# A change to a kernel

A Trainium2 kernel in raw Bass. Each change is traced through the code before it is run; then its result is given, and at the end why.

## The inputs

From the reference program:

~~~python
kernel_name = 'mk_flamingo_gated_d2_seqx_r8_9032a4'
~~~

The reference program's inputs, by name, type and shape:

~~~text
x: float32 [64, 64, 256]
ctx_2048: float32 [64, 64, 256]
g_xattn: float32 [2]
g_ffn: float32 [2]
L0_xattn_Wq: float32 [64, 64]
L0_xattn_bq: float32 [64]
L0_xattn_Wk: float32 [64, 64]
L0_xattn_bk: float32 [64]
L0_xattn_Wv: float32 [64, 64]
L0_xattn_bv: float32 [64]
L0_xattn_Wo: float32 [64, 64]
L0_xattn_bo: float32 [64]
L0_ffn_gate_w: float32 [256, 8]
L0_ffn_w_gate_up: float32 [8, 256, 1024]
L0_ffn_w_down: float32 [8, 512, 256]
L0_ffn_shared_gate_up: float32 [256, 1024]
L0_ffn_shared_down: float32 [512, 256]
L1_xattn_w_input: float32 [8, 32, 32]
L1_xattn_b_input: float32 [8, 32]
L1_xattn_w_a: float32 [8, 32, 32]
L1_xattn_b_a: float32 [8, 32]
L1_xattn_a_param: float32 [256]
L1_ffn_W1: float32 [1024, 256]
L1_ffn_W2: float32 [256, 1024]
L1_ffn_W3: float32 [1024, 256]
~~~

## The kernel

This version passes the check below. Parts that the changes do not touch are left out, as marked.

~~~python
import itertools
import math
from contextlib import ExitStack
import numpy as np
import concourse.bass as bass
from concourse import mybir
F32 = mybir.dt.float32
F32R = mybir.dt.float32r
I32 = mybir.dt.int32
U32 = mybir.dt.uint32
ACT = mybir.ActivationFunctionType
ALU = mybir.AluOpType
AX_X = mybir.AxisListType.X
P = 128
BATCH, CH, D = 64, 64, 256
TILES = BATCH * CH // P
HEADS, DH = 8, 8
UNITS, UH = 4, 4
EXPERTS, FF = 8, 512
FF2 = 1024
GROUP = 512
GT = GROUP // P
GROUPS = BATCH * CH // GROUP
EPS = 1e-5
RING = 4
# ... lines 26 to 55 left out
def attention(nc, dram, x, ident, tanh_gain, first, first_sems):
# ... lines 57 to 61 left out
    with ExitStack() as ctx:
        def sb(name, shape, dt=F32):
            return ctx.enter_context(nc.sbuf_tensor(name, shape, dt))
        def ps(name, shape, dt=F32):
            return ctx.enter_context(nc.psum_tensor(name, shape, dt))
        def sem(name):
            return nc.alloc_semaphore(name)
        w_in = sb("w_in", [P, 5, P])
        w_out = sb("w_out", [P, P])
        bias = sb("bias", [P, 6])
# ... lines 72 to 82 left out
        stats = sb("stats", [P, 6])
# ... lines 84 to 87 left out
        xn = sb("xn", [P, D])
# ... lines 89 to 92 left out
        part = {a: sb(f"{a}_part", [P, 2, D], F32R) for a in "qk"}
# ... lines 94 to 153 left out
        def _(sp):
            rows = dram["x"].rearrange("(n b) c t -> (b c) n t", b=2)
# ... lines 156 to 299 left out
        def _(dve):
# ... lines 301 to 306 left out
            def stats_of(n, c, i, k):
                wait_count(dve, s["stats_done"], n + k)
                dve.wait_ge(x_loaded[(c + k) % RING], 16 * uses(c, i, k))
                nc.vector.bn_stats(stats[:], x_row(n + k)).then_inc(s["stats_raw"], 1)
                dve.wait_ge(s["stats_raw"], n + k + 1)
                wait_count(dve, s["xn_ready"], n + k)
                wait_alone(dve)
                nc.vector.bn_aggr(mean_var[:], stats[:]).then_inc(s["stats_done"], 1)
# ... lines 315 to 337 left out
            def split_max(n, c):
                dve.wait_ge(s["max_taken"], (n + 1) * STEPS)
                wait_count(dve, s["m_turned"], n)
                rows = row_max[c % 2][:].rearrange("p (j v) -> p j v", j=UH)
# ... lines 342 to 370 left out
                last.then_inc(first_sems["stats_raw"], 1)
                dve.wait_ge(first_sems["stats_raw"], 1)
# ... lines 373 to 413 left out
        def _(act):
            act.wait_ge(more_consts_in, 3 * 16)
            nc.scalar.activation(tanh_gain[:], gains[:], ACT.Tanh).then_inc(s["tanh_ready"], 1)
            def body(n, c, i):
                for p in range(STEPS):
# ... lines 419 to 441 left out
                    if p == 6 and there(n, c, -2):
                        act.wait_ge(s["y_projected"], n - 1)
                        act.wait_ge(s["y_free"], n - 1)
                        nc.scalar.activation(y_sb[:], misc[:, 0:D], ACT.Identity, bias=out_bias[:],
                                             scale=tanh_gain[:, 0:1]).then_inc(s["y_taken"], 1)
# ... lines 447 to 457 left out
        def _(pe):
# ... lines 459 to 466 left out
            def scores(c, p):
                r = (c + 1) % RING
                for at in range(2):
                    for half_ in range(2):
                        u, j = (2 * p + at) // UH, (2 * p + at) % UH
                        rows = slice(32 * j, 32 * j + 32)
                        yield (s_ps[p % 2][:, at, half_, :], q_st[r][rows, u, half_ * P:(half_ + 1) * P],
                               k_st[r][rows, u, :])
            def scores_turned(bank, c, k, t):
                r = (c + k) % RING
                for at in range(2):
                    for half_ in range(2):
                        u, j = (2 * t + at) // UH, (2 * t + at) % UH
                        rows = slice(32 * j, 32 * j + 32)
# ... lines 481 to 518 left out
            def use_values(n, c, p):
                k, t = later(p, LAG + 2)
                if there(n, c, k):
                    r, u, half_ = (c + k) % RING, t // 2, t % 2
# ... lines 523 to 616 left out
def experts(nc, dram, x, ident, tanh_gain, xs, ys, result_at, shares, attn, flow, w13, xn_all, w2_parts,
# ... lines 618 to 623 left out
    XT_RING, XN_RING = 3, 4
# ... lines 625 to 627 left out
    with ExitStack() as ctx:
        def sb(name, shape, dt=F32):
            return ctx.enter_context(nc.sbuf_tensor(name + "_moe", shape, dt))
        def ps(name, shape, dt=F32):
            return ctx.enter_context(nc.psum_tensor(name + "_moe", shape, dt))
        def sem(name):
            return nc.alloc_semaphore(name + "_moe")
# ... lines 635 to 638 left out
        stats, mean_var, var_eps, rstd, shift, half = \
# ... lines 640 to 644 left out
        ones = sb("ones", [P, P])
# ... lines 646 to 649 left out
        xn = [xn_all[:, r, :, :] for r in range(XN_RING)]
# ... lines 651 to 672 left out
        both = sb("both", [P, 2, TILES])
# ... lines 674 to 689 left out
        before = sb("before", [P, NT_PAD])
# ... lines 691 to 708 left out
        g_ps = [ps(f"g_ps{r}", [P, GROUP]) for r in range(2)]
        u_ps = [ps(f"u_ps{r}", [P, GROUP]) for r in range(2)]
        y_ps = ps("y_ps", [P, GT, D])
        t_ps = [ps(f"t_ps{r}", [P, GROUP]) for r in range(2)]
# ... lines 713 to 756 left out
        def _(sp):
# ... lines 758 to 783 left out
            def body(n, c, i):
# ... lines 785 to 792 left out
                if there(n, -1):
                    sp.wait_ge(r2["y_taken"], n)
                    rows = ys[(n - 1) * P:n * P, :] if isinstance(n, int) else ys[bass.ds((n - 1) * P, P), :]
# ... lines 796 to 800 left out
        def _(pool):
# ... lines 802 to 813 left out
            def split(p):
                if p < 6:
                    pool.wait_ge(piece_in[p % 2], 16 * (p // 2 + 1))
                else:
                    pool.wait_ge(piece_brought[p % 2], 16 * (p // 2 - 2))
                ring = p // 3 % 3
                nc.gpsimd.tensor_copy(w_all[:, ring, 0, p % 3, :], stage[p % 2][:]).then_inc(s["w_high"], 1)
                pool.wait_ge(s["w_high"], p - 2)
                nc.gpsimd.tensor_tensor(w_all[:, ring, 1, p % 3, :], stage[p % 2][:],
                                        w_all[:, ring, 0, p % 3, :].bitcast(F32), ALU.subtract).then_inc(s["w_split"], 1)
# ... lines 824 to 897 left out
        def _(act):
# ... lines 899 to 904 left out
            def norm_of(j):
# ... lines 906 to 908 left out
                for t in range(GT):
                    last = nc.scalar.activation(xn[j % XN_RING][:, t, :], x[:, GT * j + t, :], ACT.Identity,
                                                bias=shift[:, t:t + 1], scale=rstd[:, t:t + 1])
# ... lines 912 to 996 left out
        def _(dve):
            def stats_of(j):
                for t in range(GT):
                    last = nc.vector.bn_stats(stats[:, t, :], x[:, GT * j + t, :])
                last.then_inc(s["stats_raw"], 1)
                dve.wait_ge(s["stats_raw"], j + 1)
                wait_count(dve, s["eps_added"], j)
                wait_alone(dve)
                for t in range(GT):
                    last = nc.vector.bn_aggr(mean_var[:, t, :], stats[:, t, :])
                last.then_inc(s["stats_done"], 1)
# ... lines 1008 to 1103 left out
            def add(g):
                dve.wait_ge(s["down_done"], CHUNKS * (g + 1))
                rows = x[:, GT * g:GT * g + GT, :]
# ... lines 1107 to 1278 left out
            def body(n, c, i):
# ... lines 1280 to 1295 left out
                if turning(n) is not None:
                    q = turning(n)
                    part = slice(q * GROUP, (q + 1) * GROUP)
# ... lines 1299 to 1324 left out
        def _(pe):
            def turn(j):
                pe.wait_ge(s["xn_ready"], j + 1)
                wait_count(pe, s["lo_taken"], 2 * j)
                wait_count(pe, s["logits_ready"], j)
                wait_count(pe, s["rows_made"], j - 1)
                for kc in range(2):
                    for t in range(GT):
                        last = nc.tensor.transpose(t_ps[kc][:, t * P:(t + 1) * P],
                                                   xn[j % XN_RING][:, t, kc * P:(kc + 1) * P], ident[:])
                    last.then_inc(s["turned"], 1)
# ... lines 1336 to 1489 left out
def gate_and_ffn(nc, dram, x, ident, tanh_gain, ys, result_at, shares, attn, w13, w2, context,
# ... lines 1491 to 1495 left out
    with ExitStack() as ctx:
        def sb(name, shape, dt=F32):
            return ctx.enter_context(nc.sbuf_tensor(name + "_tail", shape, dt))
        def ps(name, shape, dt=F32):
            return ctx.enter_context(nc.psum_tensor(name + "_tail", shape, dt))
        def sem(name):
            return nc.alloc_semaphore(name + "_tail")
# ... lines 1503 to 1507 left out
        ones = sb("ones", [P, 1])
        half = sb("half", [P, GT])
        gate_w = sb("gate_w", [P, 2, 2, P])
        gate_hi = sb("gate_hi", [P, 2, 2, P], F32R)
        gate_lo = sb("gate_lo", [P, 2, 2, P], F32R)
        bias = sb("bias", [P, 2, 2])
        half_bias = sb("half_bias", [P, 2, 2])
        tanh_early = sb("tanh_early", [P, 2])
        a_param = sb("a_param", [P, 2])
        decay = sb("decay", [P, 2])
# ... lines 1518 to 1520 left out
        pooled = sb("pooled", [P, 2, BATCH])
        gathered = [sb(f"gathered{q}", [P, D]) for q in range(GATHERS)]
        stats, mean_var, var_eps, rstd, shift = ({k: sb(f"{name}_{k}", [P, GT, *more]) for k in ("gate", "ffn")}
                                                 for name, more in (("stats", [6]), ("mean_var", [2]), ("var_eps", []),
                                                                    ("rstd", []), ("shift", [])))
        xn = sb("xn", [P, GT, D])
        z_hi = sb("z_hi", [P, 2, GROUP], F32R)
        z_lo = sb("z_lo", [P, 2, GROUP], F32R)
        gated = sb("gated", [P, 2, GROUP])
        tanh_x = sb("tanh_x", [P, 2, GROUP])
        a = sb("a", [P, 2, GROUP])
        rest = sb("rest", [P, 2, GROUP])
        xt_hi = [sb(f"xt_hi{r}", [P, 2, GROUP], F32R) for r in range(2)]
        xt_lo = [sb(f"xt_lo{r}", [P, 2, GROUP], F32R) for r in range(2)]
        silu = [sb(f"silu{r}", [P, GROUP]) for r in range(2)]
        h_all = [sb(f"h_all{r}", [P, GROUP]) for r in range(2)]
        selected = silu[0][:].rearrange("p (n h) -> p n h", h=4)
        g_ps = [ps(f"g_ps{r}", [P, GROUP]) for r in range(2)]
        u_ps = [ps(f"u_ps{r}", [P, GROUP]) for r in range(2)]
        y_ps = ps("y_ps", [P, GT, D])
        t_ps = ps("t_ps", [P, 2, GROUP])
        pool_ps = y_ps[:, 0:2, :].rearrange("p a (h n c) -> p (a h) n c", c=8, n=TILES)
        first_ps = y_ps[:, 2, 0:2 * GT * 8].rearrange("p (h n c) -> p h n c", h=2, c=8)
        small_in, param_in, out_stored = sem("small_in"), sem("param_in"), sem("out_stored")
        context_in = {r: sem(f"context_in{r}") for r in range(CONTEXT_EARLY, GROUPS)}
        gather_in = [sem(f"gather_in{q}") for q in range(GATHERS)]
        s = {name: sem(name) for name in
             "half_set ones_set bias_ready gate_high gate_split softplus_step decay_ready "
# ... lines 1549 to 1555 stand in the diff
                 if 0 <= j < GROUPS for m in ms]
        number = {chunk: n for n, chunk in enumerate(order)}
        def wait_bank(eng, n):
            if n >= 2:
                kind, j, m = order[n - 2]
                if kind == "ffn":
                    eng.wait_ge(s["silu_done"], CHUNKS * j + m + 1)
                    eng.wait_ge(s["product_done"], CHUNKS * j + m + 1)
                else:
                    eng.wait_ge(s["tanh_made"], 4 * j + 2 * m + 2)
        def is_group(j):
            return 0 <= j < GROUPS
        block = ctx.enter_context(nc.Block())
        @block.sync
        def _(sp):
            sp.dma_start(a_param[:], dram["a_param"]).then_inc(param_in, 16)
            rows = dram["ctx_2048"][0:BATCH, :, :].rearrange("(n b) c t -> (b c) n t", b=2)
# ... lines 1573 to 1575 left out
            for r in range(CONTEXT_EARLY, GROUPS):
                sp.dma_start(context[:, GT * r:GT * r + GT, :], rows[:, GT * r:GT * r + GT, :]).then_inc(context_in[r], 16)
            rows = out.rearrange("(n b) c t -> (b c) n t", b=2)
            for g in range(GROUPS):
                sp.wait_ge(s["added"], g + 1)
                sp.dma_start(rows[:, GT * g:GT * g + GT, :], x[:, GT * g:GT * g + GT, :]).then_inc(out_stored, 16)
            sp.wait_ge(out_stored, 16 * GROUPS)
        @block.gpsimd
        def _(pool):
            def gather(j, qs=range(2 * GT)):
                if j >= 2:
                    pool.wait_ge(s["combined"], 2 * GT * (j - 1))
                for q in qs:
                    at, r = GT * j + q % GT, 2 * GT * (j % 2) + q
                    pool.indirect_dma_start(
                        out=gathered[r][:], out_offset=None, in_=ys[:, :],
                        in_offset=bass.IndirectOffsetOnAxis(ap=result_at[:, q // GT, at:at + 1], axis=0))\
                        .then_inc(gather_in[r], 16)
            def rstd_of(k, j):
                pool.wait_ge(norm[k]["stats_done"], j + 1)
                wait_count(pool, norm[k]["shifted"], j)
                wait_count(pool, norm[k]["xn_ready"], j)
                wait_alone(pool)
                nc.gpsimd.tensor_scalar(var_eps[k][:].unsqueeze(2), mean_var[k][:, :, 1:2], EPS, None, ALU.add)\
                    .then_inc(norm[k]["eps_added"], 1)
                pool.wait_ge(norm[k]["eps_added"], j + 1)
                nc.gpsimd.tensor_tensor(rstd[k][:], var_eps[k][:], half[:], ALU.pow).then_inc(norm[k]["rstd_ready"], 1)
            def square(j):
                pool.wait_ge(s["a_done"], 2 * j + 2)
                nc.gpsimd.tensor_scalar(a[:], a[:], 1.0, None, ALU.min).then_inc(s["clipped"], 1)
# ... lines 1606 to 1611 stand in the diff
                per = GROUP // CH
                for kc in range(2):
                    part = a[:, kc, :].rearrange("p (b t) -> p b t", t=CH)
                    last = nc.gpsimd.tensor_tensor(part, part, pooled[:, kc, per * j:per * j + per].unsqueeze(2)
                                                   .to_broadcast([P, per, CH]), ALU.mult)
                last.then_inc(s["scaled"], 1)
            gather(0, [GT * w + t for t in range(GT) for w in range(2)])
# ... lines 1619 to 1629 stand in the diff
            for st in range(GROUPS):
                if is_group(st + 1):
                    square(st + 1)
                if is_group(st + 2):
                    rstd_of("gate", st + 2)
                if is_group(st + 1):
                    scale(st + 1)
                if is_group(st + 3) and st + 3 >= 2:
                    gather(st + 3)
                if is_group(st + 1):
                    rstd_of("ffn", st + 1)
        @block.scalar
        def _(act):
            def norm_of(k, j):
                act.wait_ge(norm[k]["shifted"], j + 1)
# ... lines 1645 to 1651 stand in the diff
                    if j > 0:
                        act.wait_ge(s["second_done"], number["gate", j - 1, 1] + 1)
                    nc.scalar.copy(z_hi[:, kc, :], t_ps[:, kc, :])
                    wait_count(act, s["half_made"], j)
                    nc.scalar.copy(gated[:, kc, :], t_ps[:, kc, :]).then_inc(s["gate_all_taken"], 1)
            def tanhs(j, parts=range(2)):
                wait_count(act, s["y_ready"], j)
                wait_count(act, s["gated_ready"], j)
                for kc in parts:
                    n = number["gate", j, kc]
                    act.wait_ge(s["second_done"], n + 1)
                    nc.scalar.activation(a[:, kc, :], u_ps[n % 2][:], ACT.Tanh, bias=half_bias[:, kc, 1:2],
                                         scale=0.5).then_inc(s["tanh_made"], 1)
                    nc.scalar.activation(tanh_x[:, kc, :], g_ps[n % 2][:], ACT.Tanh, bias=half_bias[:, kc, 0:1],
                                         scale=0.5).then_inc(s["tanh_made"], 1)
            def decays(j):
                act.wait_ge(s["tanh_made"], 4 * j + 4)
                for kc in range(2):
                    nc.scalar.activation(a[:, kc, :], a[:, kc, :], ACT.Exp, bias=decay[:, kc:kc + 1],
                                         scale=decay[:, kc:kc + 1]).then_inc(s["a_done"], 1)
            def root(j):
                act.wait_ge(s["squared"], j + 1)
                nc.scalar.activation(rest[:], rest[:], ACT.Sqrt, bias=ones[:], scale=-1.0).then_inc(s["rooted"], 1)
            def take_ffn(j):
                for kc in range(2):
                    act.wait_ge(s["turned_ffn"], 2 * j + kc + 1)
                    if j >= 2:
                        act.wait_ge(s["second_done"], number["ffn", j - 2, CHUNKS - 1] + 1)
                    nc.scalar.copy(xt_hi[j % 2][:, kc, :], t_ps[:, kc, :]).then_inc(s["hi_taken"], 1)
            def chunk(st, m):
                n = number["ffn", st, m]
                act.wait_ge(s["first_done"], n + 1)
                wait_count(act, s["product_done"], CHUNKS * st + m - 1)
                nc.scalar.activation(silu[m % 2][:], g_ps[n % 2][:], ACT.Silu).then_inc(s["silu_done"], 1)
            def high(st, m):
                n = CHUNKS * st + m
                act.wait_ge(s["product_done"], n + 1)
                wait_count(act, s["down_done"], n + 1 - CHUNKS)
                if n == 0:
                    act.wait_ge(s["pool_made"], 1)
                nc.scalar.copy(h_hi[:, m, :], h_all[m % 2][:]).then_inc(s["hi_done"], 1)
            act.wait_ge(param_in, 16)
            act.wait_ge(s["softplus_step"], 2)
            nc.scalar.activation(u[:], magnitude[:], ACT.Exp, scale=-1.0).then_inc(s["softplus_step"], 1)
            act.wait_ge(s["softplus_step"], 6)
            nc.scalar.activation(logged[:], one_more[:], ACT.Ln).then_inc(s["softplus_step"], 1)
# ... lines 1698 to 1708 stand in the diff
            take_gate(1)
            norm_of("ffn", 0)
            tanhs(1, [0])
            take_ffn(0)
            tanhs(1, [1])
            for st in range(GROUPS):
                for m in range(CHUNKS):
                    chunk(st, m)
                    if m > 0:
                        high(st, m - 1)
                    if m == 0 and is_group(st + 1):
                        decays(st + 1)
                    if m == 2 and is_group(st + 1):
                        root(st + 1)
                    if m == 3 and is_group(st + 2):
                        norm_of("gate", st + 2)
                    if m == 4 and is_group(st + 2):
                        take_gate(st + 2)
                    if m == 6 and is_group(st + 1):
                        norm_of("ffn", st + 1)
                    if m == 7 and is_group(st + 1):
                        take_ffn(st + 1)
                high(st, CHUNKS - 1)
                if is_group(st + 2):
# ... lines 1733 to 1740 stand in the diff
                        dve.wait_ge(s["combined"], 2 * GT * j + t + 1)
                    nc.vector.scalar_tensor_tensor(out=x[:, n, :], in0=gathered[r][:], scalar=shares[:, w, n:n + 1],
                                                   in1=x[:, n, :], op0=ALU.mult, op1=ALU.add).then_inc(s["combined"], 1)
            def combine_first():
                for t in range(GT):
                    for w in range(2):
                        dve.wait_ge(gather_in[GT * w + t], 16)
                        if w == 1:
                            dve.wait_ge(s["combined"], 2 * t + 1)
                        nc.vector.scalar_tensor_tensor(out=x[:, t, :], in0=gathered[GT * w + t][:], scalar=shares[:, w, t:t + 1],
                                                       in1=x[:, t, :], op0=ALU.mult, op1=ALU.add).then_inc(s["combined"], 1)
                    dve.wait_ge(s["combined"], 2 * t + 2)
# ... lines 1753 to 1763 stand in the diff
                else:
                    dve.wait_ge(s["updated"], j + 1)
                for t in range(GT):
                    last = nc.vector.bn_stats(stats[k][:, t, :], x[:, GT * j + t, :])
                last.then_inc(norm[k]["stats_raw"], 1)
                add_stats(k, j)
            def add_stats(k, j):
                dve.wait_ge(norm[k]["stats_raw"], j + 1)
                wait_count(dve, norm[k]["eps_added"], j)
                wait_alone(dve)
                for t in range(GT):
                    last = nc.vector.bn_aggr(mean_var[k][:, t, :], stats[k][:, t, :])
                last.then_inc(norm[k]["stats_done"], 1)
            def shift_of(k, j):
                dve.wait_ge(norm[k]["rstd_ready"], j + 1)
                wait_count(dve, norm[k]["xn_ready"], j)
                nc.vector.scalar_tensor_tensor(out=shift[k][:].unsqueeze(2), in0=mean_var[k][:, :, 0:1], scalar=-1.0,
                                               in1=rstd[k][:].unsqueeze(2), op0=ALU.mult, op1=ALU.mult)\
                    .then_inc(norm[k]["shifted"], 1)
            def low_gate(j, parts=range(2)):
                for kc in parts:
                    dve.wait_ge(s["gate_all_taken"], 2 * j + kc + 1)
                    nc.vector.tensor_tensor(z_lo[:, kc, :], gated[:, kc, :], z_hi[:, kc, :].bitcast(F32), ALU.subtract)\
                        .then_inc(s["gate_lo_taken"], 1)
            def low_ffn(j):
                for kc in range(2):
                    dve.wait_ge(s["hi_taken"], 2 * j + kc + 1)
                    nc.vector.tensor_tensor(xt_lo[j % 2][:, kc, :], t_ps[:, kc, :], xt_hi[j % 2][:, kc, :].bitcast(F32),
                                            ALU.subtract).then_inc(s["lo_taken"], 1)
            def use_gate(j):
                dve.wait_ge(s["tanh_made"], 4 * j + 4)
                dve.wait_ge(s["gate_all_taken"], 2 * j + 2)
                nc.vector.scalar_tensor_tensor(out=gated[:], in0=tanh_x[:], scalar=1.0, in1=gated[:],
                                               op0=ALU.add, op1=ALU.mult).then_inc(s["gated_ready"], 1)
            def make_y(j):
                dve.wait_ge(s["rooted"], j + 1)
                dve.wait_ge(s["gated_ready"], j + 1)
                nc.vector.scalar_tensor_tensor(out=rest[:], in0=gated[:], scalar=0.5, in1=rest[:],
                                               op0=ALU.mult, op1=ALU.mult).then_inc(s["half_made"], 1)
                dve.wait_ge(s["half_made"], j + 1)
                dve.wait_ge(s["scaled"], j + 1)
                nc.vector.tensor_tensor(rest[:], rest[:], a[:], ALU.add).then_inc(s["y_ready"], 1)
            def update(j):
                dve.wait_ge(s["turned_back"], 2 * j + 2)
                rows = x[:, GT * j:GT * j + GT, :]
                nc.vector.scalar_tensor_tensor(out=rows, in0=t_ps[:].rearrange("p a (t d) -> p (a t) d", d=D),
                                               scalar=tanh_gain[:, 2:3], in1=rows, op0=ALU.mult, op1=ALU.add)\
                    .then_inc(s["updated"], 1)
# ... lines 1812 to 1824 left out
            def add(g):
                dve.wait_ge(s["down_done"], CHUNKS * (g + 1))
                rows = x[:, GT * g:GT * g + GT, :]
                nc.vector.scalar_tensor_tensor(out=rows, in0=y_ps[:], scalar=tanh_gain[:, 3:4], in1=rows,
                                               op0=ALU.mult, op1=ALU.add).then_inc(s["added"], 1)
            def softplus():
# ... lines 1831 to 1857 left out
                nc.vector.tensor_scalar(decay[:], result[:], -4.0, None, ALU.mult).then_inc(s["decay_ready"], 1)
            softplus()
            dve.wait_ge(small_in, 48)
            nc.vector.tensor_scalar(half_bias[:], bias[:], 0.5, None, ALU.mult).then_inc(s["bias_ready"], 1)
            nc.vector.tensor_copy(gate_hi[:], gate_w[:]).then_inc(s["gate_high"], 1)
            dve.wait_ge(s["gate_high"], 1)
            nc.vector.tensor_tensor(gate_lo[:], gate_w[:], gate_hi[:].bitcast(F32), ALU.subtract)\
                .then_inc(s["gate_split"], 1)
            def select_pooled(k):
                sums, first, n = (first_ps, 0, GT) if k == 0 else (pool_ps[:, :, GT:TILES, :], GT, TILES - GT)
                chosen = selected[:, 2 * 2 * first:2 * 2 * (first + n), :]
                dve.wait_ge(s["pool_made"], k + 1)
                nc.vector.tensor_tensor(chosen.rearrange("p (h m) c -> p h m c", h=2), sums.rearrange("p h n (b c) -> p h (n b) c", c=4),
                                        head_mask[:].unsqueeze(1).unsqueeze(1).to_broadcast([P, 2, 2 * n, 4]), ALU.mult)\
                    .then_inc(s["pool_selected"], 1)
                dve.wait_ge(s["pool_selected"], k + 1)
                nc.vector.tensor_reduce(pooled[:, :, 2 * first:2 * (first + n)], chosen.rearrange("p (h m) c -> p h m c", h=2), AX_X, ALU.add)\
                    .then_inc(s["pooled_ready"], 1)
# ... lines 1876 to 1890 stand in the diff
            low_gate(1, [1])
            select_pooled(1)
            low_ffn(0)
            for st in range(GROUPS):
                for m in range(CHUNKS):
                    product(st, m)
                    if m > 0:
                        low(st, m - 1)
                    if m == 0 and is_group(st + 2):
                        combine(st + 2, 0)
                    if m == 1 and is_group(st - 1):
                        add(st - 1)
                    if m == 1 and is_group(st + 2):
                        combine(st + 2, 1)
                    if m == 2 and is_group(st + 2):
                        stats_of("gate", st + 2)
                    if m == 2 and is_group(st + 1):
                        use_gate(st + 1)
                    if m == 3 and is_group(st + 2):
                        shift_of("gate", st + 2)
                    if m == 3 and is_group(st + 1):
                        make_y(st + 1)
                    if m == 4 and is_group(st + 2):
                        low_gate(st + 2)
                    if m == 5 and is_group(st + 1):
                        update(st + 1)
                        stats_of("ffn", st + 1)
                    if m == 6 and is_group(st + 1):
                        shift_of("ffn", st + 1)
                    if m == 7 and is_group(st + 1):
                        low_ffn(st + 1)
                low(st, CHUNKS - 1)
# ... lines 1923 to 1928 stand in the diff
                    if j == 1:
                        pe.wait_ge(s["updated"], 1)
                    wait_count(pe, s["lo_taken"], 2 * (j - 1))
                else:
                    pe.wait_ge(s["updated"], j + 1)
                    if j == 0:
                        pe.wait_ge(s["gate_all_taken"], 4)
                for kc in range(2):
                    for t in range(GT):
                        last = nc.tensor.transpose(t_ps[:, kc, t * P:(t + 1) * P], xn[:, t, kc * P:(kc + 1) * P], ident[:])
                    last.then_inc(s["turned_" + k], 1)
            def turn_back(j):
                pe.wait_ge(s["y_ready"], j + 1)
                if j == 0:
                    pe.wait_ge(s["gate_all_taken"], 2)
                elif is_group(j + 1):
                    pe.wait_ge(s["gate_all_taken"], 2 * j + 4)
                else:
                    pe.wait_ge(s["lo_taken"], 2 * j)
                for t in range(GT):
                    for kc in range(2):
                        last = nc.tensor.transpose(t_ps[:, t // 2, t % 2 * D + kc * P:t % 2 * D + (kc + 1) * P],
                                                   rest[:, kc, t * P:(t + 1) * P], ident[:])
                    if t % 2 == 1:
                        last.then_inc(s["turned_back"], 1)
            def gates(j, parts=range(2)):
                for kc in parts:
                    n = number["gate", j, kc]
                    pe.wait_ge(s["gate_lo_taken"], 2 * j + kc + 1)
                    wait_bank(pe, n)
                    for bank, gate, done in ((g_ps, 0, "first_done"), (u_ps, 1, "second_done")):
                        for t, (w, xt) in enumerate(((gate_hi, z_hi), (gate_lo, z_hi), (gate_hi, z_lo))):
                            last = nc.tensor.matmul(bank[n % 2][:], w[:, kc, gate, :], xt[:, kc, :],
                                                    start=(t == 0), stop=(t == 2))
                        last.then_inc(s[done], 1)
            def products(st, m):
# ... lines 1965 to 1967 left out
                for bank, base, done in ((g_ps, 0, "first_done"), (u_ps, FF2, "second_done")):
                    at = base + m * P
                    for t, (kc, w, b) in enumerate((kc, w, b) for kc in range(2)
                                                   for w, b in ((w13_hi, 0), (w13_lo, 0), (w13_hi, 1))):
                        last = nc.tensor.matmul(bank[n % 2][:], w[:, kc, at:at + P], xt[b][:, kc, :],
                                                start=(t == 0), stop=(t == 5))
                    last.then_inc(s[done], 1)
            def down(g, m):
                pe.wait_ge(s["lo_done"], CHUNKS * g + m + 1)
                if m == 0:
                    wait_count(pe, s["added"], g)
                for t in range(GT):
                    for b, (h, w) in enumerate(((h_hi, w2_hi), (h_hi, w2_lo), (h_lo, w2_hi))):
                        last = nc.tensor.matmul(y_ps[:, t, :], h[:, m, t * P:(t + 1) * P], w[:, m * D:(m + 1) * D],
# ... lines 1982 to 2009 stand in the diff
                for m in range(CHUNKS):
                    products(st, m)
                    if m == 5 and is_group(st + 1):
                        turn_back(st + 1)
                    if m == 7 and is_group(st + 1) and not is_group(st + 2):
                        turn("ffn", st + 1)
                    if m >= 2:
                        if st == 0 and m == 2:
                            pe.wait_ge(s["pooled_ready"], 2)
                        down(st, m - 2)
                    if m < 2 and is_group(st - 1):
                        down(st - 1, CHUNKS - 2 + m)
                    if m == 4 and is_group(st + 2):
                        turn("gate", st + 2)
# ... lines 2024 to 2029 left out
def program(nc, dram, out):
    with ExitStack() as ctx:
        x = ctx.enter_context(nc.sbuf_tensor("x_sb", [P, TILES, D], F32))
        ident = ctx.enter_context(nc.sbuf_tensor("ident", [P, P], F32))
        tanh_gain = ctx.enter_context(nc.sbuf_tensor("tanh_gain", [P, 4], F32))
# ... lines 2035 to 2038 left out
        ys = nc.dram_tensor("sorted_results", (TILES_MAX * P, D), F32, kind="Internal").ap()
        with ExitStack() as ahead:
            ahead.enter_context(nc.sbuf_tensor("below_first", [P, EXPERTS_BELOW], F32))
# ... lines 2042 to 2046 left out
        with ExitStack() as early:
            def sb(name, shape):
                return early.enter_context(nc.sbuf_tensor(name + "_moe", shape, F32R))
# ... lines 2050 to 2054 left out
        xn_all = ctx.enter_context(nc.sbuf_tensor("xn_moe", [P, 4, GT, D], F32))
        with nc.sbuf_tensor("context_last", [P, TILES, D], F32) as context:
# ... lines 2057 to 2061 left out
def layouts(a):
# ... lines 2063 to 2074 left out
    out = {
# ... lines 2076 to 2082 left out
        "bias": np.stack([bq[ch_of], bq[swap], bk[ch_of], bk[swap], bo[plain], bv[np.tile(paired, 2)]], 1),
# ... lines 2084 to 2099 left out
    for gate, w in enumerate((a["L1_xattn_w_input"], a["L1_xattn_w_a"])):
# ... lines 2101 to 2119 left out
def kernel(**inputs):
# ... lines 2121 to 2124 left out
    dram = {name: nc.dram_tensor(f"in_{name}", v.shape, mybir.dt.from_np(v.dtype), kind="ExternalInput").ap()
# ... lines 2126 to 2128 left out
    done = run_bass_kernel_spmd(nc, [{f"in_{name}": v for name, v in arrays.items()}], core_ids=[0])
    return done.results[0]["out"]
~~~

## The check

Each version is built for the chip and then run in the instruction-level simulator with its race detector on. The run must end, and the outputs must be finite and agree with the reference within bounds. A version can fail by a data race, a semaphore race, a deadlock, NaN or inf, wrong values, a read of memory that it has not written, or a refusal by the build. The simulator fills memory that was never written with NaN and refuses most reads of bytes that still belong to an earlier tile.

## Change 1, to the kernel above

~~~diff
--- before.py
+++ after.py
@@ -1549,7 +1549,9 @@
              "pool_made pool_selected pooled_ready combined "
              "turned_gate turned_ffn turned_back gate_all_taken gate_lo_taken hi_taken lo_taken "
              "tanh_made a_done clipped squared scaled rooted gated_ready half_made y_ready updated "
-             "first_done second_done silu_done product_done hi_done lo_done down_done added".split()}
+             "first_done second_done silu_done product_done hi_done lo_done down_done added "
+             "gate_hi_taken first_clipped first_squared first_scaled first_rooted first_half first_y first_updated".split()}
+        tile_xn = {k: sem("tile_xn_" + k) for k in ("gate", "ffn")}
         norm = {k: {name: sem(name + "_" + k) for name in
                     "stats_raw stats_done eps_added rstd_ready shifted xn_ready".split()} for k in ("gate", "ffn")}
         order = [(kind, j, m) for st in STEPS for kind, j, ms in (("ffn", st, range(CHUNKS)), ("gate", st + 2, range(2)))
@@ -1606,6 +1608,13 @@
                 pool.wait_ge(s["clipped"], j + 1)
                 wait_count(pool, s["turned_back"], 2 * j)
                 nc.gpsimd.tensor_tensor(rest[:], a[:], a[:], ALU.mult).then_inc(s["squared"], 1)
+            def scale_first(kc):
+                per = GROUP // CH
+                pool.wait_ge(s["pooled_ready"], 1)
+                pool.wait_ge(s["squared" if kc else "first_squared"], 1)
+                part = a[:, kc, :].rearrange("p (b t) -> p b t", t=CH)
+                nc.gpsimd.tensor_tensor(part, part, pooled[:, kc, 0:per].unsqueeze(2).to_broadcast([P, per, CH]), ALU.mult)\
+                    .then_inc(s["scaled" if kc else "first_scaled"], 1)
             def scale(j):
                 pool.wait_ge(s["pooled_ready"], min(j, 1) + 1)
                 pool.wait_ge(s["squared"], j + 1)
@@ -1619,11 +1628,12 @@
             nc.gpsimd.memset(half[:], -0.5).then_inc(s["half_set"], 1)
             nc.gpsimd.memset(ones[:], 1.0).then_inc(s["ones_set"], 1)
             pool.wait_ge(s["half_set"], 1)
-            gather(1, range(0, 3))
+            gather(1, range(0, 2))
             rstd_of("gate", 0)
-            gather(1, range(3, 2 * GT))
+            gather(1, range(2, 2 * GT))
+            scale_first(0)
             rstd_of("gate", 1)
-            scale(0)
+            scale_first(1)
             gather(2, range(0, 4))
             rstd_of("ffn", 0)
             gather(2, range(4, 2 * GT))
@@ -1645,7 +1655,32 @@
                 for t in range(GT):
                     last = nc.scalar.activation(xn[:, t, :], x[:, GT * j + t, :], ACT.Identity,
                                                 bias=shift[k][:, t:t + 1], scale=rstd[k][:, t:t + 1])
+                    if j == 0 and t < GT - 1:
+                        last.then_inc(tile_xn[k], 1)
                 last.then_inc(norm[k]["xn_ready"], 1)
+            def take_first_gate():
+                for kc in range(2):
+                    act.wait_ge(s["turned_gate"], kc + 1)
+                    nc.scalar.copy(z_hi[:, kc, :], t_ps[:, kc, :]).then_inc(s["gate_hi_taken"], 1)
+                for kc in range(2):
+                    act.wait_ge(s["gate_lo_taken"], kc + 1)
+                    nc.scalar.copy(gated[:, kc, :], t_ps[:, kc, :]).then_inc(s["gate_all_taken"], 1)
+            def first_gates():
+                for kc in range(2):
+                    act.wait_ge(s["second_done"], number["gate", 0, kc] + 1)
+                    nc.scalar.activation(a[:, kc, :], u_ps[kc][:], ACT.Tanh, bias=half_bias[:, kc, 1:2],
+                                         scale=0.5).then_inc(s["tanh_made"], 1)
+                    act.wait_ge(s["tanh_made"], kc + 1)
+                    nc.scalar.activation(a[:, kc, :], a[:, kc, :], ACT.Exp, bias=decay[:, kc:kc + 1],
+                                         scale=decay[:, kc:kc + 1]).then_inc(s["a_done"], 1)
+                for kc in range(2):
+                    act.wait_ge(s["first_done"], number["gate", 0, kc] + 1)
+                    nc.scalar.activation(tanh_x[:, kc, :], g_ps[kc][:], ACT.Tanh, bias=half_bias[:, kc, 0:1],
+                                         scale=0.5).then_inc(s["tanh_made"], 1)
+                for kc in range(2):
+                    act.wait_ge(s["squared" if kc else "first_squared"], 1)
+                    nc.scalar.activation(rest[:, kc, :], rest[:, kc, :], ACT.Sqrt, bias=ones[:], scale=-1.0)\
+                        .then_inc(s["rooted" if kc else "first_rooted"], 1)
             def take_gate(j):
                 for kc in range(2):
                     act.wait_ge(s["turned_gate"], 2 * j + kc + 1)
@@ -1698,11 +1733,10 @@
             act.wait_ge(s["bias_ready"], 1)
             act.wait_ge(s["decay_ready"], 1)
             act.wait_ge(s["ones_set"], 1)
+            nc.scalar.activation(tanh_early[:], half_bias[:, 0, :], ACT.Tanh)
             norm_of("gate", 0)
-            take_gate(0)
-            tanhs(0)
-            decays(0)
-            root(0)
+            take_first_gate()
+            first_gates()
             norm_of("gate", 1)
             act.wait_ge(s["bias_ready"], 1)
             nc.scalar.activation(tanh_early[:], half_bias[:, 0, :], ACT.Tanh)
@@ -1733,8 +1767,8 @@
                     tanhs(st + 2)
         @block.vector
         def _(dve):
-            def combine(j, w):
-                for t in range(GT):
+            def combine(j, w, ts=range(GT)):
+                for t in ts:
                     n, r = GT * j + t, 2 * GT * (j % 2) + GT * w + t
                     dve.wait_ge(gather_in[r], 16 * (j // 2 + 1))
                     if w == 1:
@@ -1753,11 +1787,35 @@
                     last = nc.vector.bn_stats(stats["gate"][:, t, :], x[:, t, :])
                 last.then_inc(norm["gate"]["stats_raw"], 1)
                 add_stats("gate", 0)
-            def square_first():
-                dve.wait_ge(s["a_done"], 2)
-                nc.vector.tensor_scalar(a[:], a[:], 1.0, None, ALU.min).then_inc(s["clipped"], 1)
-                dve.wait_ge(s["clipped"], 1)
-                nc.vector.tensor_tensor(rest[:], a[:], a[:], ALU.mult).then_inc(s["squared"], 1)
+            def square_first(kc):
+                clipped, squared = ("clipped", "squared") if kc else ("first_clipped", "first_squared")
+                dve.wait_ge(s["a_done"], kc + 1)
+                nc.vector.tensor_scalar(a[:, kc, :], a[:, kc, :], 1.0, None, ALU.min).then_inc(s[clipped], 1)
+                dve.wait_ge(s[clipped], 1)
+                nc.vector.tensor_tensor(rest[:, kc, :], a[:, kc, :], a[:, kc, :], ALU.mult).then_inc(s[squared], 1)
+            def low_first_gate():
+                for kc in range(2):
+                    dve.wait_ge(s["gate_hi_taken"], kc + 1)
+                    nc.vector.tensor_tensor(z_lo[:, kc, :], t_ps[:, kc, :], z_hi[:, kc, :].bitcast(F32), ALU.subtract)\
+                        .then_inc(s["gate_lo_taken"], 1)
+            def first_y():
+                dve.wait_ge(s["gated_ready"], 1)
+                for kc in range(2):
+                    rooted, half_, scaled, y = ("rooted", "half_made", "scaled", "y_ready") if kc else \
+                        ("first_rooted", "first_half", "first_scaled", "first_y")
+                    dve.wait_ge(s[rooted], 1)
+                    nc.vector.scalar_tensor_tensor(out=rest[:, kc, :], in0=gated[:, kc, :], scalar=0.5, in1=rest[:, kc, :],
+                                                   op0=ALU.mult, op1=ALU.mult).then_inc(s[half_], 1)
+                    dve.wait_ge(s[half_], 1)
+                    dve.wait_ge(s[scaled], 1)
+                    nc.vector.tensor_tensor(rest[:, kc, :], rest[:, kc, :], a[:, kc, :], ALU.add).then_inc(s[y], 1)
+            def first_update():
+                for b in range(2):
+                    dve.wait_ge(s["turned_back"], b + 1)
+                    rows = x[:, 2 * b:2 * b + 2, :]
+                    nc.vector.scalar_tensor_tensor(out=rows, in0=t_ps[:, b, :].rearrange("p (t d) -> p t d", d=D),
+                                                   scalar=tanh_gain[:, 2:3], in1=rows, op0=ALU.mult, op1=ALU.add)\
+                        .then_inc(s["updated" if b else "first_updated"], 1)
             def stats_of(k, j):
                 if k == "gate":
                     dve.wait_ge(s["combined"], 2 * GT * (j + 1))
@@ -1876,15 +1934,22 @@
             combine_first()
             shift_of("gate", 0)
             select_pooled(0)
-            low_gate(0)
             combine(1, 0)
-            combine(1, 1)
-            stats_of("gate", 1)
+            low_first_gate()
+            for t in range(GT):
+                combine(1, 1, [t])
+                dve.wait_ge(s["combined"], 3 * GT + t + 1)
+                last = nc.vector.bn_stats(stats["gate"][:, t, :], x[:, GT + t, :])
+                if t == 2:
+                    square_first(0)
+            last.then_inc(norm["gate"]["stats_raw"], 1)
+            add_stats("gate", 1)
+            square_first(1)
             use_gate(0)
-            square_first()
             shift_of("gate", 1)
-            make_y(0)
-            update(0)
+            first_y()
+            first_update()
+            dve.wait_ge(s["first_updated"], 1)
             stats_of("ffn", 0)
             low_gate(1, [0])
             shift_of("ffn", 0)
@@ -1923,6 +1988,40 @@
             add(GROUPS - 1)
         @block.tensor
         def _(pe):
+            def turn_first(k):
+                if k == "ffn":
+                    pe.wait_ge(s["updated"], 1)
+                    pe.wait_ge(s["gate_all_taken"], 4)
+                for t in range(GT):
+                    if t < GT - 1:
+                        pe.wait_ge(tile_xn[k], t + 1)
+                    else:
+                        pe.wait_ge(norm[k]["xn_ready"], 1)
+                    for kc in range(2):
+                        last = nc.tensor.transpose(t_ps[:, kc, t * P:(t + 1) * P], xn[:, t, kc * P:(kc + 1) * P], ident[:])
+                        if t == GT - 1:
+                            last.then_inc(s["turned_" + k], 1)
+            def turn_first_back():
+                for kc in range(2):
+                    if kc == 0:
+                        pe.wait_ge(s["first_y"], 1)
+                        pe.wait_ge(s["gate_all_taken"], 2)
+                    else:
+                        pe.wait_ge(s["y_ready"], 1)
+                    for t in range(GT):
+                        last = nc.tensor.transpose(t_ps[:, t // 2, t % 2 * D + kc * P:t % 2 * D + (kc + 1) * P],
+                                                   rest[:, kc, t * P:(t + 1) * P], ident[:])
+                        if kc == 1 and t % 2 == 1:
+                            last.then_inc(s["turned_back"], 1)
+            def first_gates():
+                for bank, gate, done in ((u_ps, 1, "second_done"), (g_ps, 0, "first_done")):
+                    for kc in range(2):
+                        pe.wait_ge(s["gate_hi_taken"], kc + 1)
+                        nc.tensor.matmul(bank[kc][:], gate_hi[:, kc, gate, :], z_hi[:, kc, :], start=True, stop=False)
+                        nc.tensor.matmul(bank[kc][:], gate_lo[:, kc, gate, :], z_hi[:, kc, :], start=False, stop=False)
+                        pe.wait_ge(s["gate_lo_taken"], kc + 1)
+                        nc.tensor.matmul(bank[kc][:], gate_hi[:, kc, gate, :], z_lo[:, kc, :], start=False, stop=True)\
+                            .then_inc(s[done], 1)
             def turn(k, j):
                 pe.wait_ge(norm[k]["xn_ready"], j + 1)
                 if k == "gate":
@@ -1982,28 +2081,30 @@
                                                 start=(m == 0 and b == 0 and t % 2 == 0),
                                                 stop=(m == CHUNKS - 1 and b == 2), skip_group_check=True)
                 last.then_inc(s["down_done"], 1)
-            def add_up(groups):
+            def add_up(groups, ts=range(GT)):
                 for j in groups:
                     if j == 0:
                         pe.wait_ge(context_early, 16 * CONTEXT_EARLY)
                     elif j >= CONTEXT_EARLY:
                         pe.wait_ge(context_in[j], 16)
-                    for n in range(GT * j, GT * j + GT):
+                    for n in (GT * j + t for t in ts):
                         for half_ in range(2):
                             last = nc.tensor.matmul((first_ps if j == 0 else pool_ps)[:, half_, n, :],
                                                     context[:, n, half_ * P:(half_ + 1) * P],
                                                     attn[:, n, half_, :], start=True, stop=True)
-                    if j in (0, GROUPS - 1):
+                    if j in (0, GROUPS - 1) and GT - 1 in ts:
                         last.then_inc(s["pool_made"], 1)
             add_up(range(0, 5))
             pe.wait_ge(s["gate_split"], 1)
-            turn("gate", 0)
-            gates(0)
-            add_up(range(5, GROUPS))
-            turn_back(0)
+            turn_first("gate")
+            first_gates()
+            add_up(range(5, GROUPS - 1))
+            turn_first_back()
+            add_up([GROUPS - 1], range(0, 2))
             turn("gate", 1)
+            add_up([GROUPS - 1], range(2, GT))
             gates(1, [0])
-            turn("ffn", 0)
+            turn_first("ffn")
             gates(1, [1])
             for st in range(GROUPS):
                 pe.wait_ge(s["lo_taken"], 2 * st + 2)
~~~

### Trace

1. Hunks in order.
 - Semaphores: `gate_hi_taken`, seven `first_*`, two `tile_xn`.
 - Pool: `scale_first(kc)` on halves of `a`; gather(1) split at 2 instead of 3; `scale(0)` becomes two calls around `rstd_of("gate", 1)`.
 - ACT: `norm_of` signals `tile_xn` for j = 0; `take_first_gate`, `first_gates`; an extra `tanh_early`; the calls `take_gate(0)`, `tanhs(0)`, `decays(0)`, `root(0)` go.
 - DVE: `combine` takes `ts`; `square_first(kc)`, `low_first_gate`, `first_y`, `first_update`; stats of group 1 run per tile.
 - PE: `turn_first`, `turn_first_back`, `first_gates`; `add_up` takes `ts`, and its last group is split around `turn("gate", 1)`.

2. Tile signals. ACT increments `tile_xn[k]` at t = 0, 1, 2 and `xn_ready` at t = 3. PE waits for `tile_xn` at 1, 2, 3, then `xn_ready` at 1. Each tile is written before it is transposed. `turned_gate` rises only at t = 3, once per kc, so it reaches 2. ACT overwrites xn in `norm_of("gate", 1)` only after `take_first_gate` waited for 2. The ffn turn overwrites follow `take_gate(1)` (turned_gate 4) and `take_ffn(0)` (turned_ffn 2).

3. Do ACT and DVE meet in a t_ps bank? t_ps[:, kc] is 512 fp32, one bank each. ACT copies z_hi 0 from bank 0, while PE may still write bank 1's last block. DVE reads bank 0 after `gate_hi_taken` 1, while ACT is on bank 1. ACT's next bank 0 read waits for `gate_lo_taken` 1. DVE's bank 1 read waits for `gate_hi_taken` 2, and ACT's second bank 1 read for `gate_lo_taken` 2. Every pair on one bank is ordered, as the Trainium skill's PSUM page demands by bank and quadrant.

4. PE `first_gates` runs u_ps[0], u_ps[1], g_ps[0], g_ps[1], each a full start-to-stop group in its own bank. z_hi and z_lo are both waited for. `second_done` reaches 2, then `first_done` 2. The gate 0 chunks are numbers 0 and 1 and gate 1's are 2 and 3, if STEPS begins at -2 (its line is left out, but `wait_bank` leaving n < 2 free fits). ACT's waits of kc + 1 match.

5. The order changed, so what about waits with the old meaning? `take_gate(1)` waits for `second_done` at 2 before overwriting z_hi, and g matmuls may still be reading it by that count alone. ACT, however, already waited for `first_done` at 2 in its `tanh_x` loop, and that covers all six g matmuls. DVE's z_lo rewrite waits for `gate_all_taken` 3, which ACT gives later still. No hazard.

6. `wait_bank(pe, 2)` waits for `tanh_made` at 2. The increments are now u0, u1, g0, g1, so 2 no longer says that g_ps[0] was read. Does anything else order the g_ps[0] write in `gates(1, [0])`? PE first passed `y_ready` 1 in `turn_first_back`. That follows `first_y`, which waits for `gated_ready`, and `use_gate(0)` waits for `tanh_made` at 4. So g_ps[0] and g_ps[1] are both read by then. For n = 3 the wait is 4. The weakened count is covered.

7. Buffer a, kc = 0: ACT Tanh, wait `tanh_made` 1, Exp, `a_done` 1; DVE clips, waits `first_clipped`, squares into rest, `first_squared`; Pool waits for that and scales in place, `first_scaled`; DVE adds. For kc = 1 the plain names are used, reaching 1 each. The later users expect `clipped` 2, `squared` 2, `scaled` 2, `rooted` 2 and `a_done` 4 for group 1, and those totals hold. `pooled_ready` 1 covers columns 0:8, exactly `0:per` with per = 8. Pool reads SBUF only.

8. Could a later increment of `clipped` or `squared`, by Pool this time, satisfy the DVE or ACT wait at 1? Pool's `square(1)` needs `a_done` 4, hence `tanhs(1)` with `y_ready` 1, well after those waits passed. No semaphore race there.

9. rest: ACT takes the root per half after its squared semaphore; DVE multiplies after rooted, waits `first_half`/`half_made`, then `first_scaled`/`scaled`, and adds. PE reads half 0 after `first_y`, half 1 after `y_ready`. gated is overwritten by `take_gate(1)` after `half_made` 1, which is the kc = 1 increment; DVE had itself waited for `first_half` before. Pool's later write of rest waits for `turned_back` 2.

10. `turn_first_back`, kc = 0, writes both t_ps banks. `gate_all_taken` 2 covers ACT, and DVE's low reads precede it through `gate_lo_taken`. `turned_back` is 1 after kc 1, t 1, when bank 0 is complete, and 2 after t 3. `first_update` with b = 0 reads bank 0 while PE writes bank 1. `turn("gate", 1)` waits for `updated` 1, the b = 1 increment; b = 0 ran ahead on DVE, a strict FIFO queue by the Trainium skill's TensorE page. Its reads are done too. DVE waits for `first_updated`, and `stats_of` for `updated`, before reading x.

11. DVE statistics of group 1. `combined` is 8 after `combine_first` and 12 after `combine(1, 0)`. Tile t waits for 9 + t before the second add and for 13 + t before bn_stats. At t = 3 that is 16, the old value. `last` stays the bn_stats of t = 3, since `square_first` has its own scope. The old stats were consumed, because `shift_of("gate", 0)` waited for `rstd_ready`, which follows `stats_done`. The body of `wait_alone` is left out.

12. Is there a cycle?
 - Pool: all of gather(1) is issued before `scale_first(0)`, so DVE's combines up to t = 2 are fed.
 - `square_first(0)` needs `a_done` 1, through PE's u_ps[0], which needs only `low_first_gate`, earlier on DVE.
 - Pool's `rstd_of("gate", 1)` needs `add_stats`, which waits for nothing from Pool but `eps_added` 1.
 - `scale_first(1)` needs `square_first(1)`, next on DVE. `use_gate(0)` needs ACT's g tanh, placed before the roots. `shift_of("gate", 1)` needs Pool's rstd, already issued ahead of `scale_first(1)`. `first_y` then has all inputs.
 - ACT's `norm_of("gate", 1)` follows roots that need only squares.
 - PE waits on `y_ready`, which needs none of its later work. All chains end.

13. `add_up`: tiles 28, 29, then 30, 31; `GT - 1 in ts` is false for range(0, 2), so `pool_made` rises at j = 0 and after tile 31, giving 2. Only `select_pooled(1)` waits for 2, after `low_gate(1, [1])`, whose producers do not depend on it. Columns are disjoint, each matmul starts and stops alone, and pool_ps lies in another bank than first_ps.

14. `turn_first("ffn")` keeps `updated` 1 and `gate_all_taken` 4; `low_gate(1)` reads gated, not t_ps. `tanh_early` is written twice on ACT, but ACT's own wait on `tanh_made` lies between. half_bias is ready by `bias_ready`. No SBUF grows. Ten semaphores are added; the total cannot be formed from the printed lines.

15. Weighing: no fault found. The riskiest new access is the reordered g_ps read against `gates(1, [0])`, closed by `dve.wait_ge(s["tanh_made"], 4 * j + 4)` in `use_gate` through `y_ready`. The semaphore total is the residual doubt. The forecast is a pass.

Verdict before the run: it passes the check (chance of passing: 88 in 100).

### Result

The version passed the check.

## Why change 1 passed

A near version failed with a data race:

~~~text
PsumBankConflict: PSUM bank conflict (core 0): DVE READ(t_ps_tail) and the earlier Activation READ(t_ps_tail) both use PSUM bank 6, partitions 0-31, and nothing orders them: the earlier instruction is Activation instruction #1135 and engine DVE is only synchronized with Activation instructions through #1133.
Prior Instruction I-13686 : ACT TensorCopy out=[dt.float32@gated_tail_set:[[1024, 128], [1, 512]]] in=[dt.float32@t_ps_tail_set:[[1024, 128], [1, 512]]]  update:S[gate_all_taken_tail]++1
[cut]
~~~

From that version to this one:

~~~diff
--- before.py
+++ after.py
@@ -1664,4 +1664,5 @@
                     nc.scalar.copy(z_hi[:, kc, :], t_ps[:, kc, :]).then_inc(s["gate_hi_taken"], 1)
                 for kc in range(2):
+                    act.wait_ge(s["gate_lo_taken"], kc + 1)
                     nc.scalar.copy(gated[:, kc, :], t_ps[:, kc, :]).then_inc(s["gate_all_taken"], 1)
             def first_gates():
~~~

The easiest place to break is PSUM: in the first gate ACT and DVE both read the same `t_ps` bank. `t_ps` is `[P, 2, GROUP]`, so each kc half is 512 fp32, one 2 KiB bank. For each kc, ACT copies to `z_hi`, DVE subtracts for `z_lo`, and ACT copies again to `gated`.

`gate_hi_taken` puts DVE after the first copy only. The second copy is ordered by `act.wait_ge(s["gate_lo_taken"], kc + 1)`, because DVE's subtract increments `gate_lo_taken`. While ACT reads one half for `gated`, DVE can be only in the other half's bank.

The near version lacks exactly that line. Its message names the ACT copy into `gated_tail` (ACT #1135) and a DVE read of `t_ps_tail`, both in bank 6, with DVE synchronized only through #1133. The DVE read is likely the kc = 0 subtract, whose wait reaches only the first `z_hi` copy: `g_ps`, `u_ps` and `y_ps` take six banks before `t_ps`, so bank 6 is its first half if banks are given in order. The message does not print the half.

The rule is in the PSUM page and agrees with the message: two engines may not use one bank and quadrant at once, reads against reads included. Before the change, DVE took `z_lo` from `gated` in SBUF after `gate_all_taken`, so that pair did not exist. The near version on a chip: not run.

The trace in hindsight. The forecast was right. Step 3 decided it: it found the ACT and DVE reads of one bank and closed them with the wait for `gate_lo_taken`, the line whose removal fails.

Step 15 called the g_ps read the riskiest access; the near run shows the t_ps reads are a place that breaks. Step 4, and step 6 after it, rested on a left-out `STEPS` line and step 11 left `wait_alone` open. The pass settles those for the check, and also the semaphore total in step 14, where the ten added names recount as 1 + 7 + 2.

To carry over. When a change makes a second engine read a PSUM bank directly instead of an SBUF copy, check that every read of that bank by either engine is ordered by a semaphore, reads against reads included.
